# A change to a kernel

A Trainium2 kernel in Tile for eight cores. Each change is traced through the code before it is run; then its result is given, and at the end why.

## The inputs

From the reference program:

~~~python
kernel_name = 'mk_adj_preln_d2_adj_r2_79a6ce'
~~~

The reference program's inputs, by name, type and shape, before any split over the cores:

~~~text
x: bfloat16 [4096, 128]
adj: bfloat16 [4096, 4096]
L0_gnn_W0: bfloat16 [128, 128]
L0_gnn_b0: bfloat16 [128]
L0_gnn_W1: bfloat16 [128, 128]
L0_gnn_b1: bfloat16 [128]
L1_gnn_W: bfloat16 [128, 128]
L1_gnn_b: bfloat16 [128]
~~~

## The kernel

This version passes the check below.

~~~python
import numpy as np
import concourse.bass as bass
from concourse import mybir
from concourse.masks import make_identity
BF = mybir.dt.bfloat16
F32 = mybir.dt.float32
I32 = mybir.dt.int32
ALU = mybir.AluOpType
ACTF = mybir.ActivationFunctionType
AX = mybir.AxisListType.X
XY = mybir.AxisListType.XY
ET = mybir.EngineType
GROUPS = [list(range(8))]
N, E, P, R, T = 4096, 128, 128, 8, 4
OWN = N // R
W1 = 130
HO = 256
NW = 2 * W1
SCALE = 1.0 / float(E) ** 0.5
EPS = 1e-5
SAFE = 50.0
def input_shard_spec():
    row = ("core_a", "core_b", "hbm")
    return {"x": (row, None), "adj": (row, None)}
def kernel(tc, ins, outs):
    nc = tc.nc
    x, adj, out = ins["x"], ins["adj"], outs[0]
    V, S, PE, G, SP = nc.vector, nc.scalar, nc.tensor, nc.gpsimd, nc.sync
    with (
        tc.tile_pool(name="sb", bufs=1) as sb,
        tc.tile_pool(name="wk", bufs=4) as wk,
        tc.tile_pool(name="wx", bufs=3) as wx,
        tc.tile_pool(name="wm", bufs=7) as wm,
        tc.tile_pool(name="pa", bufs=2, space=bass.MemoryType.PSUM) as pa,
        tc.tile_pool(name="pt", bufs=2, space=bass.MemoryType.PSUM) as pt,
        tc.tile_pool(name="pg", bufs=1, space=bass.MemoryType.PSUM) as pg,
    ):
        hT = [[sb.tile([P, HO], BF, name=f"hT{l}{h}") for h in range(2)] for l in range(2)]
        nat = [[sb.tile([P, NW], BF, name=f"nat{l}{h}") for h in range(2)] for l in range(2)]
        hTall = [[sb.tile([P, R, HO], BF, name=f"hTall{l}{h}") for h in range(2)] for l in range(2)]
        natall = [[sb.tile([P, R, NW], BF, name=f"natall{l}{h}") for h in range(2)] for l in range(2)]
        hs = [sb.tile([P, 2 * E], BF, name=f"hs{h}") for h in range(2)]
        hsall = [sb.tile([P, R, 2 * E], BF, name=f"hsall{h}") for h in range(2)]
        res = [sb.tile([P, 2 * E], BF, name=f"res{h}") for h in range(2)]
        resall = [sb.tile([P, R, 2 * E], BF, name=f"resall{h}") for h in range(2)]
        fl = sb.tile([P, 2], F32, name="fl")
        fla = sb.tile([P, R, 2], F32, name="fla")
        fb = sb.tile([P, 2], F32, name="fb")
        fba = sb.tile([P, R, 2], F32, name="fba")
        fm = sb.tile([P, 2], F32, name="fm")
        fma = sb.tile([P, R, 2], F32, name="fma")
        shared = [t[:] for t in (*hTall[0], *hTall[1], *natall[0], *natall[1], *hsall, *resall, fla, fba, fma)]
        with (
            tc.collective(replica_groups=GROUPS, shared_outs=shared, sems=15) as cc,
            tc.manual_schedule(engines={ET.PE, ET.DVE, ET.Activation, ET.Pool, ET.SP}),
        ):
            free = list(cc.sems)
            def gather(dst, src):
                sem = free.pop(0)
                inc = cc.remote_dma_broadcast_einops(dst, src, remote_sem=sem, repeat="R p f -> S p R f")
                cc.wait_inc(sem, inc, acquire=[dst])
            def own_nat(l, t):
                return nat[l][t // 2][:, (t % 2) * W1:(t % 2) * W1 + E]
            x_sb = sb.tile([P, T, E], BF, name="x_sb")
            adjn = [sb.tile([P, T, 512], BF, name=f"adjn{r}") for r in range(R)]
            def load_adj(r):
                return SP.dma_start(out=adjn[r][:], in_=adj[:, r * 512:(r + 1) * 512].rearrange("(p t) j -> p t j", t=T))
            SP.dma_start(out=x_sb[:], in_=x[:, :].rearrange("(p t) e -> p t e", t=T))
            for r in range(3):
                load_adj(r)
            warm = sb.tile([P, 512], BF, name="warm")
            V.memset(warm[:], 0.0)
            ident = sb.tile([P, P], BF, name="ident")
            make_identity(nc, ident[:])
            mhalf = sb.tile([P, T], F32, name="mhalf")
            G.memset(mhalf[:], -0.5)
            for l in range(2):
                for h in range(2):
                    G.memset(nat[l][h][:].rearrange("p (t w) -> p t w", w=W1)[:, :, E:W1], 1.0)
            ones = sb.tile([P, P], BF, name="ones")
            G.memset(ones[:], 1.0)
            ones32 = sb.tile([P, P], F32, name="ones32")
            G.memset(ones32[:], 1.0)
            pw_ = pt.tile([P, 512], F32, name="tp")
            for _ in range(8):
                PE.matmul(pw_[:], lhsT=warm[:, 0:P], rhs=warm[:], start=True, stop=True, skip_group_check=True)
            mv = [wk.tile([P, 2, 2], F32, name="mv") for h in range(2)]
            rs = [wk.tile([P, 2], F32, name="rs") for h in range(2)]
            u0 = [wk.tile([P, E], F32, name="u") for t in range(T)]
            n2 = sb.tile([P, 8], F32, name="n2")
            sts = [wk.tile([P, 6], F32, name="st") for t in range(T)]
            def stats(t):
                V.bn_stats(sts[t][:], x_sb[:, t, :])
            def aggr(t):
                V.bn_aggr(mv[t // 2][:, t % 2, :], sts[t][:])
            def rstd(h):
                V.tensor_scalar(rs[h][:], mv[h][:, :, 1], EPS, None, op0=ALU.add)
                G.tensor_tensor(rs[h][:], rs[h][:], mhalf[:, 0:2], op=ALU.pow)
            def hT_own(h, ev):
                ph = pa.tile([P, 1024], BF, name="att")
                for k in range(2):
                    PE.transpose(ph[:, k * P:(k + 1) * P], own_nat(0, 2 * h + k), ident[:])
                e = ev(hT[0][h][:], ph[:, 0:HO])
                gather(hTall[0][h][:], hT[0][h][:])
                return e
            adjT = [sb.tile([P, 2, T, OWN], BF, name=f"adjT{q}") for q in range(4)]
            mskT = [sb.tile([P, 2, T, OWN], BF, name=f"mskT{q}") for q in range(4)]
            def transpose_half(r, tp, ev, early=False):
                    q, r2 = divmod(r, 2)
                    ps = pa.tile([P, 1024], BF, name="att") if early else pt.tile([P, 1024], BF, name="tp")
                    for t2 in range(2):
                        for t in range(T):
                            src = adjn[r][:, t, :].rearrange("p (c s) -> p s c", s=T)[:, 2 * tp + t2, :]
                            PE.transpose(ps[:, t2 * 512 + t * P:t2 * 512 + (t + 1) * P], src, ident[:])
                    o = adjT[q][:, r2, 2 * tp:2 * tp + 2, :].rearrange("p t i -> p (t i)")
                    return lambda: ev(o, ps[:])
            def masks(r, halves=(0, 1)):
                q, r2 = divmod(r, 2)
                for tp in halves:
                    o = adjT[q][:, r2, 2 * tp:2 * tp + 2, :].rearrange("p t i -> p (t i)")
                    V.tensor_scalar(mskT[q][:, r2, 2 * tp:2 * tp + 2, :].rearrange("p t i -> p (t i)"), o, 0.0, None, op0=ALU.is_gt)
            for t in range(3):
                stats(t)
            aggr(0)
            stats(3)
            aggr(1)
            rstd(0)
            aggr(2)
            aggr(3)
            rstd(1)
            for t in range(2):
                V.tensor_scalar(u0[t][:], x_sb[:, t, :], mv[0][:, t, 0:1], 0.0, op0=ALU.subtract, op1=ALU.max)
            nmr = wk.tile([P, 2], F32, name="nmr")
            for t in range(2):
                V.tensor_scalar(own_nat(0, t), u0[t][:], rs[0][:, t:t + 1], None, op0=ALU.mult)
            V.scalar_tensor_tensor(nmr[:], mv[1][:, :, 0], -1.0, rs[1][:], op0=ALU.mult, op1=ALU.mult)
            for t in range(2):
                S.activation(own_nat(0, 2 + t), x_sb[:, 2 + t, :], ACTF.Relu, bias=nmr[:, t:t + 1], scale=rs[1][:, t:t + 1])
            e0 = transpose_half(0, 0, V.tensor_copy)
            hT_own(0, V.tensor_copy)
            e0()
            e0 = transpose_half(0, 1, S.copy)
            last = hT_own(1, S.copy)
            e0()
            for h in range(2):
                gather(natall[0][h][:], nat[0][h][:])
            wn = sb.tile([P, 3, E], BF, name="wn")
            brow = sb.tile([1, 3, E], BF, name="brow")
            names = (("L0_gnn_W0", "L0_gnn_b0"), ("L0_gnn_W1", "L0_gnn_b1"), ("L1_gnn_W", "L1_gnn_b"))
            for r in range(3, R):
                d = load_adj(r)
                if r == 3:
                    tc.add_manual_dep(d.ins, last.ins.name, mybir.DependencyInfo(mybir.DependencyClass.Sync, mybir.DependencyReason.DATA), reason="exchange first")
                    for k, (w, b) in enumerate(names):
                        SP.dma_start(out=wn[:, k, :], in_=ins[w][:, :])
                        SP.dma_start(out=brow[:, k, :], in_=ins[b][:].unsqueeze(0))
            for h in range(2):
                G.tensor_tensor(n2[:, 4 + 2 * h:6 + 2 * h], rs[h][:], rs[h][:], op=ALU.mult)
                G.tensor_tensor(n2[:, 4 + 2 * h:6 + 2 * h], n2[:, 4 + 2 * h:6 + 2 * h], mv[h][:, :, 1], op=ALU.mult)
            G.tensor_scalar(n2[:, 4:8], n2[:, 4:8], float(E), None, op0=ALU.mult)
            nz = sb.tile([P, T], F32, name="nz")
            V.tensor_scalar(nz[:], adjn[0][:, :, 0], 0.0, None, op0=ALU.not_equal)
            V.tensor_reduce(fl[:, 0:1], nz[:], axis=AX, op=ALU.add)
            e0 = transpose_half(1, 0, V.tensor_copy, True)
            e1 = transpose_half(1, 1, S.copy, True)
            masks(0, (0,))
            e0()
            masks(0, (1,))
            e1()
            masks(1)
            WT = sb.tile([P, 3, E], BF, name="WT")
            bT = sb.tile([P, 3], F32, name="bT")
            ident32 = sb.tile([P, P], F32, name="ident32")
            bB = sb.tile([P, E], F32, name="bB")
            def weights():
                pw = pt.tile([P, 1024], BF, name="tp")
                for k in range(3):
                    PE.transpose(pw[:, k * E:(k + 1) * E], wn[:, k, :], ident[:])
                S.copy(WT[:].rearrange("p k e -> p (k e)"), pw[:, 0:3 * E])
                pb = pt.tile([P, 512], F32, name="tp")
                for k in range(3):
                    PE.matmul(pb[:, k:k + 1], lhsT=brow[0:1, k, :], rhs=ones[0:1, 0:1], start=True, stop=True, skip_group_check=True)
                PE.matmul(pb[:, 128:256], lhsT=ones[0:1, :], rhs=brow[0:1, 2, :], start=True, stop=True, skip_group_check=True)
                V.tensor_copy(bT[:], pb[:, 0:3])
                V.tensor_copy(bB[:], pb[:, 128:256])
                G.tensor_copy(ident32[:], ident[:])
            def own_sums(l, dst, ts):
                pS = pt.tile([P, 512], F32, name="tp")
                for t in ts:
                    PE.matmul(pS[:, 0:1], lhsT=own_nat(l, t), rhs=ones[:, 0:1], start=(t == ts[0]), stop=(t == ts[-1]), skip_group_check=True)
                V.tensor_copy(dst, pS[:, 0:1])
            bc = {}
            def counts():
                own_sums(0, fl[:, 1:2], range(T))
                gather(fla[:], fl[:])
            def bounds_a():
                V.memset(fb[:], 0.0)
                po = pt.tile([P, 512], F32, name="tp")
                for h in range(2):
                    PE.matmul(po[:, h * 256:(h + 1) * 256], lhsT=WT[:, 0, :], rhs=hT[0][h][:], start=True, stop=True, skip_group_check=True)
                bc["sq"] = sq = wk.tile([P, 512], BF, name="sq")
                S.activation(sq[:], po[:], ACTF.Square, bias=bT[:, 0:1])
            def bounds_b():
                pS = pt.tile([P, 512], F32, name="tp")
                for t in range(T):
                    PE.matmul(pS[:, t:t + 1], lhsT=bc["sq"][:, t * P:(t + 1) * P], rhs=ones[:, 0:1], start=True, stop=True, skip_group_check=True)
                V.tensor_copy(n2[:, 0:4], pS[:, 0:4])
                V.tensor_reduce(fb[:, 0:1], n2[:], axis=AX, op=ALU.max)
                gather(fba[:], fb[:])
            rk = nc.inline_tensor(np.repeat(np.arange(8, dtype=np.float32)[:, None] * OWN, P, 1), name="rkoff")
            pidf = sb.tile([P, 1], F32, name="pidf")
            iota_i = sb.tile([P, T], F32, name="iota_i")
            def rowids():
                pid = G.partition_id()
                G.dma_start(out=pidf[:], in_=rk[bass.ds(pid, 1), :].rearrange("o p -> p o"))
                G.iota(iota_i[:], pattern=[[1, T]], base=0, channel_multiplier=T, allow_small_or_imprecise_dtypes=True)
            alpha = sb.tile([P, T], F32, name="alpha")
            oma = sb.tile([P, T], F32, name="oma")
            dOma = sb.tile([P, T, P], BF, name="dOma")
            dAl = sb.tile([P, T, P], BF, name="dAl")
            nf = sb.tile([P, 1], F32, name="nf")
            gi = sb.tile([P, T], F32, name="gi")
            unsafe = sb.tile([1, 1], I32, name="unsafe")
            safe = sb.tile([1, 1], F32, name="safe")
            sc = sb.tile([P, 1], F32, name="sc")
            mg = sb.tile([P, 2], F32, name="mg")
            mm = sb.tile([1, 1], F32, name="mm")
            def mixing_a():
                V.tensor_reduce(mg[:, 1:2], fla[:, :, 0], axis=AX, op=ALU.add)
                means_a(0)
            def mixing_b():
                pn = pt.tile([P, 512], F32, name="tp")
                PE.matmul(pn[:, 0:1], lhsT=ones32[:], rhs=mg[:, 1:2], start=True, stop=True, skip_group_check=True)
                V.tensor_copy(nf[:], pn[:, 0:1])
                V.tensor_scalar(gi[:], iota_i[:], pidf[:], nf[:], op0=ALU.add, op1=ALU.is_ge)
                G.tensor_scalar(alpha[:], gi[:], 0.5, None, op0=ALU.mult)
                G.tensor_scalar(oma[:], gi[:], -0.5, 1.0, op0=ALU.mult, op1=ALU.add)
                for t in range(T):
                    G.tensor_scalar(dOma[:, t, :], ident[:], oma[:, t:t + 1], None, op0=ALU.mult)
                    G.tensor_scalar(dAl[:, t, :], ident[:], alpha[:, t:t + 1], None, op0=ALU.mult)
            def safety_a():
                V.tensor_reduce(mg[:, 0:1], fba[:, :, 0], axis=AX, op=ALU.max)
            def safety_b():
                pn = pt.tile([P, 512], F32, name="tp")
                PE.matmul(pn[0:1, 128:256], lhsT=mg[:, 0:1], rhs=ident32[:], start=True, stop=True, skip_group_check=True)
                V.tensor_reduce(mm[:], pn[0:1, 128:256], axis=AX, op=ALU.max)
                V.tensor_scalar(safe[:], mm[:], SAFE / SCALE, None, op0=ALU.is_le)
                G.tensor_scalar(unsafe[:], safe[:], -1.0, 1.0, op0=ALU.mult, op1=ALU.add)
            def safety_c():
                pn = pt.tile([P, 512], F32, name="tp")
                PE.matmul(pn[:, 0:1], lhsT=ones32[0:1, :], rhs=safe[0:1, 0:1], start=True, stop=True, skip_group_check=True)
                V.tensor_copy(sc[:], pn[:, 0:1])
            def guard(h):
                V.tensor_scalar(hTo[h][:], hT[1][h][:], sc[:], None, op0=ALU.mult)
            s8 = [sb.tile([P, 2], F32, name=f"s8{l}") for l in range(2)]
            Sbc = [sb.tile([P, E], F32, name=f"Sbc{l}") for l in range(2)]
            dS = [sb.tile([P, P], F32, name=f"dS{l}") for l in range(2)]
            def means_a(l):
                V.tensor_reduce(s8[l][:, 0:1], fla[:, :, 1] if l == 0 else fma[:], axis=AX if l == 0 else XY, op=ALU.add)
                V.tensor_scalar(dS[l][:], ident[:], s8[l][:, 0:1], None, op0=ALU.mult)
            def means_b(l):
                pS = pt.tile([P, 512], F32, name="tp")
                PE.matmul(pS[:, 0:P], lhsT=ones32[:], rhs=dS[l][:], start=True, stop=True, skip_group_check=True)
                V.tensor_scalar(Sbc[l][:], pS[:, 0:P], 0.5 / N, None, op0=ALU.mult)
            agg = [None, None]
            hTo = [sb.tile([P, HO], BF, name=f"hTo{h}") for h in range(2)]
            def att_exp(u):
                l, ih, chunks, msk, first, final = u["d"]
                ps = pa.tile([P, 1024], F32, name="att")
                for k, (r, tj) in enumerate(chunks):
                    PE.matmul(ps[:, k * 256:(k + 1) * 256], lhsT=hTall[l][tj // 2][:, r, (tj % 2) * P:(tj % 2 + 1) * P], rhs=hT[0][ih][:] if l == 0 else hTo[ih][:], start=True, stop=True, skip_group_check=True)
                u["ex"] = wx.tile([P, 1024], BF, name="ex")
                S.activation(u["ex"][:], ps[:], ACTF.Exp, scale=SCALE)
            def mul(u):
                l, ih, chunks, msk, first, final = u["d"]
                u["em"] = wm.tile([P, 1024], BF, name="em")
                pat = "p (a b i) -> p a b i" if len(msk.shape) == 4 else "p (a i) -> p a i"
                kw = dict(a=2, b=2) if len(msk.shape) == 4 else dict(a=4)
                V.tensor_tensor(u["em"][:].rearrange(pat, **kw), u["ex"][:].rearrange(pat, **kw), msk, op=ALU.mult)
            def agg_mm(u):
                l, ih, chunks, msk, first, final = u["d"]
                if first:
                    agg[ih] = pg.tile([P, 512], F32, name=f"agg{ih}")
                for k, (r, tj) in enumerate(chunks):
                    rhs = natall[l][tj // 2][:, r, (tj % 2) * W1:(tj % 2) * W1 + E + 1]
                    for t2 in range(2):
                        PE.matmul(agg[ih][:, t2 * 256:t2 * 256 + E + 1], lhsT=u["em"][:, k * 256 + t2 * P:k * 256 + (t2 + 1) * P], rhs=rhs, start=(first and k == 0 and t2 == 0), stop=(final and k == 3), skip_group_check=True)
            def rank_unit(l, ih, r, first, final):
                q, r2 = divmod(r, 2)
                return {"d": (l, ih, [(r, t) for t in range(T)], mskT[q][:, r2, :, ih * 256:(ih + 1) * 256], first, final)}
            def pair_unit(l, ih, q, jh, first, final):
                return {"d": (l, ih, [(2 * q + r2, 2 * jh + k) for r2 in range(2) for k in range(2)], mskT[q][:, :, 2 * jh:2 * jh + 2, ih * 256:(ih + 1) * 256], first, final)}
            def stream(units, lag, now, mid, post):
                masked = done = 0
                for n, u in enumerate(units):
                    att_exp(u)
                    for f in mid[n]:
                        f()
                    while masked < n + (n in now):
                        mul(units[masked])
                        masked += 1
                    while done < masked and done <= n - lag(done):
                        agg_mm(units[done])
                        done += 1
                    for f in post[n]:
                        f()
                for k in range(masked, len(units)):
                    mul(units[k])
                for k in range(done, len(units)):
                    agg_mm(units[k])
            zz = sb.tile([P, T], F32, name="zz")
            za = sb.tile([P, T], F32, name="za")
            Gx = sb.tile([P, T, E], F32, name="Gx")
            x1 = sb.tile([P, T, E], F32, name="x1")
            x1b = sb.tile([P, T, E], F32, name="x1b")
            def sums_of(h):
                return agg[h][:].rearrange("p (t w) -> p t w", w=256)[:, :, E]
            def ratio(c, h, first):
                hsl = slice(2 * h, 2 * h + 2)
                den = wk.tile([P, 2], F32, name="den")
                c["ra"] = wk.tile([P, 2], F32, name="ra")
                V.tensor_scalar(den[:], sums_of(h), 0.5, None, op0=ALU.max)
                if first:
                    V.tensor_scalar(zz[:, hsl], sums_of(h), 0.0, None, op0=ALU.is_equal)
                V.reciprocal(c["ra"][:], den[:])
                if not first:
                    V.tensor_tensor(c["ra"][:], alpha[:, hsl], c["ra"][:], op=ALU.mult)
            def chain0(h):
                c = {}
                def s1():
                    pv = c["pv"] = pt.tile([P, 512], F32, name="tp")
                    for k in range(2):
                        t = 2 * h + k
                        PE.matmul(pv[:, k * P:(k + 1) * P], lhsT=own_nat(0, t), rhs=dOma[:, t, :], start=(k == 0), stop=False, skip_group_check=True)
                    ratio(c, h, True)
                    for k in range(2):
                        t = 2 * h + k
                        U = wk.tile([P, E], BF, name="U")
                        dra = wk.tile([P, P], BF, name="dra")
                        V.scalar_tensor_tensor(U[:], Sbc[0][:], zz[:, t:t + 1], agg[h][:, k * 256:k * 256 + E], op0=ALU.mult, op1=ALU.add)
                        V.tensor_scalar(dra[:], dAl[:, t, :], c["ra"][:, k:k + 1], None, op0=ALU.mult)
                        c[k] = (U, dra)
                def s2():
                    pv = c["pv"]
                    for k in range(2):
                        PE.matmul(pv[:, k * P:(k + 1) * P], lhsT=c[k][0][:], rhs=c[k][1][:], start=False, stop=True, skip_group_check=True)
                    c["vT"] = wk.tile([P, 256], BF, name="vT")
                    V.tensor_copy(c["vT"][:], pv[:, 0:256])
                def s3():
                    po = pt.tile([P, 512], F32, name="tp")
                    PE.matmul(po[:, 0:256], lhsT=WT[:, 0, :], rhs=c["vT"][:], start=True, stop=True, skip_group_check=True)
                    V.tensor_scalar(hT[1][h][:], po[:, 0:256], bT[:, 0:1], 0.0, op0=ALU.add, op1=ALU.max)
                    gather(hTall[1][h][:], hT[1][h][:])
                def s4():
                    po = pt.tile([P, 512], F32, name="tp")
                    for k in range(2):
                        o = po[:, k * E:(k + 1) * E]
                        PE.matmul(o, lhsT=ones[0:1, :], rhs=brow[0:1, 1, :], start=True, stop=False, skip_group_check=True)
                        PE.matmul(o, lhsT=hT[1][h][:, k * P:(k + 1) * P], rhs=WT[:, 1, :], start=False, stop=True, skip_group_check=True)
                    V.tensor_copy(nat[1][h][:].rearrange("p (t w) -> p t w", w=W1)[:, :, 0:E], po[:, 0:256].rearrange("p (t w) -> p t w", w=E))
                    gather(natall[1][h][:], nat[1][h][:])
                def s5():
                    own_sums(1, fm[:, h:h + 1], (2 * h, 2 * h + 1))
                return s1, s2, s3, s4, s5
            def own_terms(h):
                for t in (2 * h, 2 * h + 1):
                    G.tensor_scalar(Gx[:, t, :], own_nat(1, t), oma[:, t:t + 1], None, op0=ALU.mult)
            def lone_terms():
                G.tensor_tensor(za[:], zz[:], gi[:], op=ALU.mult)
                for t in range(T):
                    zs = wk.tile([P, E], F32, name="zs")
                    G.tensor_scalar(zs[:], Sbc[1][:], za[:, t:t + 1], None, op0=ALU.mult)
                    G.tensor_tensor(Gx[:, t, :], Gx[:, t, :], zs[:], op=ALU.add)
            deg2 = sb.tile([P, T, 2], F32, name="deg2")
            deg = sb.tile([P, T], F32, name="deg")
            dis = sb.tile([P, T], F32, name="dis")
            def degree_add(a, b, t):
                G.tensor_tensor(adjn[a][:, t, :], adjn[a][:, t, :], adjn[b][:, t, :], op=ALU.add)
            def degree(k, t):
                junk = wk.tile([P, 512], BF, name="junk")
                V.tensor_scalar(junk[:], adjn[4 * k][:, t, :], 1.0, 0.0, op0=ALU.mult, op1=ALU.add, accum_out=deg2[:, t, k:k + 1])
            def degree_end():
                V.tensor_reduce(deg[:], deg2[:], axis=AX, op=ALU.add)
                V.tensor_scalar(deg[:], deg[:], 1.0, None, op0=ALU.add)
                G.tensor_tensor(dis[:], deg[:], mhalf[:], op=ALU.pow)
            def chain1(h):
                c = {}
                hsl = slice(2 * h, 2 * h + 2)
                def s1():
                    ratio(c, h, False)
                    for k in range(2):
                        V.scalar_tensor_tensor(x1[:, 2 * h + k, :], agg[h][:, k * 256:k * 256 + E], c["ra"][:, k:k + 1], Gx[:, 2 * h + k, :], op0=ALU.mult, op1=ALU.add)
                    for k in range(2):
                        t = 2 * h + k
                        V.scalar_tensor_tensor(x1[:, t, :], x1[:, t, :], 0.0, x_sb[:, t, :], op0=ALU.max, op1=ALU.add)
                def s2():
                    m = c["m"] = wk.tile([P, 2, 2], F32, name="mv")
                    st = [wk.tile([P, 6], F32, name="st") for k in range(2)]
                    for k in range(2):
                        V.bn_stats(st[k][:], x1[:, 2 * h + k, :])
                    for k in range(2):
                        V.bn_aggr(m[:, k, :], st[k][:])
                    r_ = c["r"] = wk.tile([P, 2], F32, name="rs")
                    V.scalar_tensor_tensor(r_[:], m[:, :, 1], EPS, deg[:, hsl], op0=ALU.add, op1=ALU.mult)
                    G.tensor_tensor(r_[:], r_[:], mhalf[:, 0:2], op=ALU.pow)
                    c["u"] = []
                    for k in range(2):
                        u = wk.tile([P, E], F32, name="u")
                        V.tensor_scalar(u[:], x1[:, 2 * h + k, :], m[:, k, 0:1], 0.0, op0=ALU.subtract, op1=ALU.max)
                        c["u"].append(u)
                def s3():
                    for k in range(2):
                        V.tensor_scalar(hs[h][:, k * E:(k + 1) * E], c["u"][k][:], c["r"][:, k:k + 1], None, op0=ALU.mult)
                    gather(hsall[h][:], hs[h][:])
                    G.tensor_tensor(x1b[:, hsl, :], x1[:, hsl, :], bB[:].unsqueeze(1).to_broadcast([P, 2, E]), op=ALU.add)
                return s1, s2, s3
            units = [pair_unit(0, 0, 0, 0, True, False), pair_unit(0, 1, 0, 0, True, False), pair_unit(0, 0, 0, 1, False, False), pair_unit(0, 1, 0, 1, False, False)]
            units += [rank_unit(0, 0, 2, False, False), rank_unit(0, 1, 2, False, False)]
            units += [rank_unit(0, 0, r, False, r == 7) for r in range(3, R)]
            units += [rank_unit(0, 1, r, False, r == 7) for r in range(3, R)]
            units += [pair_unit(1, 0, q, 0, q == 0, False) for q in range(4)]
            units += [pair_unit(1, 1, q, 0, q == 0, False) for q in range(2)]
            units += [pair_unit(1, 0, q, 1, False, q == 3) for q in range(4)]
            units += [pair_unit(1, 1, q, 0, False, False) for q in range(2, 4)]
            units += [pair_unit(1, 1, q, 1, False, q == 3) for q in range(4)]
            A, B, C, D = chain0(0), chain0(1), chain1(0), chain1(1)
            mid = {n: [] for n in range(len(units))}
            post = {n: [] for n in range(len(units))}
            def add_degree(n, a, b, *ts):
                post[n] += [lambda t=t: degree_add(a, b, t) for t in ts]
            tr = {1: 2, 5: 3, 6: 4, 7: 5, 8: 6, 9: 7}
            for n, r in tr.items():
                mid[n] += [lambda r=r: transpose_half(r, 0, S.copy)()]
                post[n] += [lambda r=r: transpose_half(r, 1, V.tensor_copy)(), lambda r=r: masks(r)]
            for n in range(4):
                add_degree(n, 0, 1, n)
            post[2] += [counts]
            post[2] += [rowids]
            post[3] += [mixing_a]
            post[4] += [mixing_b, lambda: means_b(0)]
            mid[10] += [weights]
            post[10] += [bounds_a]
            mid[11] += [bounds_b]
            add_degree(6, 2, 3, 0, 1)
            add_degree(7, 2, 3, 2, 3)
            add_degree(8, 4, 5, 0, 1)
            add_degree(9, 4, 5, 2, 3)
            add_degree(10, 6, 7, 0, 1)
            add_degree(11, 6, 7, 2, 3)
            post[12] += [A[0]]
            mid[13] += [A[1], safety_a]
            mid[14] += [A[2]]
            post[14] += [A[3]]
            mid[15] += [safety_b]
            post[15] += [A[4], safety_c, lambda: guard(0)]
            add_degree(15, 0, 2, 0, 1)
            add_degree(16, 0, 2, 2, 3)
            post[17] += [B[0]]
            mid[18] += [B[1]]
            mid[19] += [B[2]]
            post[19] += [B[3], lambda: guard(1)]
            post[20] += [B[4], lambda: gather(fma[:], fm[:])]
            add_degree(20, 4, 6, 0, 1)
            add_degree(21, 4, 6, 2, 3)
            post[21] += [lambda: own_terms(0), lambda: own_terms(1)]
            for t in range(T):
                post[20 + t] += [lambda t=t: degree(0, t)]
                post[22 + t] += [lambda t=t: degree(1, t)]
            mid[23] += [lambda: means_a(1)]
            mid[24] += [lambda: means_b(1)]
            post[24] += [lone_terms]
            post[25] += [degree_end]
            post[27] += [C[0]]
            post[28] += [C[1]]
            post[29] += [C[2]]
            stream(units, lambda m: 2 if m in (5, 6, 7, 8, 9, 10, 14, 15, 24, 25) else 3, set(tr), mid, post)
            for f in D:
                f()
            go = [pg.tile([P, 512], F32, name=f"agg{h}") for h in range(2)]
            ov = out[:, :].rearrange("(r p t) e -> p r t e", p=P, t=T)
            def gcn(ih, jh):
                first = jh == 0
                if ih == jh:
                    for k in range(2):
                        PE.matmul(go[ih][:, k * P:(k + 1) * P], lhsT=hs[ih][:, k * E:(k + 1) * E], rhs=ident[:], start=(first and k == 0), stop=False, skip_group_check=True)
                for r in range(R):
                    for k in range(2):
                        q, r2 = divmod(r, 2)
                        PE.matmul(go[ih][:, 0:256], lhsT=hsall[jh][:, r, k * E:(k + 1) * E], rhs=adjT[q][:, r2, 2 * jh + k, ih * 256:(ih + 1) * 256], start=(first and ih != jh and r == 0 and k == 0), stop=(jh == 1 and r == 7 and k == 1), skip_group_check=True)
            gcn(0, 0)
            gcn(1, 0)
            keep = pt.tile([P, 512], F32, name="tp")
            for _ in range(18):
                PE.matmul(keep[:, 0:256], lhsT=ident[:], rhs=hs[0][:], start=True, stop=True, skip_group_check=True)
            gT = [wk.tile([P, 256], BF, name="vT") for _ in range(2)]
            def finish(ih):
                fo = pt.tile([P, 512], F32, name="tp")
                for k in range(2):
                    PE.matmul(fo[:, k * E:(k + 1) * E], lhsT=gT[ih][:, k * P:(k + 1) * P], rhs=WT[:, 2, :], start=True, stop=True, skip_group_check=True)
                for k in range(2):
                    t = 2 * ih + k
                    V.scalar_tensor_tensor(res[ih][:, k * E:(k + 1) * E], fo[:, k * E:(k + 1) * E], dis[:, t:t + 1], x1b[:, t, :], op0=ALU.mult, op1=ALU.add)
                gather(resall[ih][:], res[ih][:])
                SP.dma_start(out=ov[:, :, 2 * ih:2 * ih + 2, :], in_=resall[ih][:].rearrange("p r (t e) -> p r t e", t=2))
            gcn(0, 1)
            S.copy(gT[0][:], go[0][:, 0:256])
            gcn(1, 1)
            finish(0)
            S.copy(gT[1][:], go[1][:, 0:256])
            finish(1)
~~~

## The check

Each version is built for the chip and then run in the instruction-level simulator with its race detector on. The run must end, and the outputs must be finite and agree with the reference within bounds. A version can fail by a data race, a semaphore race, a deadlock, NaN or inf, wrong values, a read of memory that it has not written, or a refusal by the build. The simulator fills memory that was never written with NaN and refuses most reads of bytes that still belong to an earlier tile. Tile gives a tile its slot at its first write; tiles of one tag take their slots in the order in which the code first writes them, while other ready work may be reordered; a deadlock over slots is found when the kernel is built.

## Change 1, to the kernel above

~~~diff
--- before.py
+++ after.py
@@ -43,15 +43,13 @@
         hsall = [sb.tile([P, R, 2 * E], BF, name=f"hsall{h}") for h in range(2)]
         res = [sb.tile([P, 2 * E], BF, name=f"res{h}") for h in range(2)]
         resall = [sb.tile([P, R, 2 * E], BF, name=f"resall{h}") for h in range(2)]
-        fl = sb.tile([P, 2], F32, name="fl")
-        fla = sb.tile([P, R, 2], F32, name="fla")
-        fb = sb.tile([P, 2], F32, name="fb")
-        fba = sb.tile([P, R, 2], F32, name="fba")
+        fl = sb.tile([P, 4], F32, name="fl")
+        fla = sb.tile([P, R, 4], F32, name="fla")
         fm = sb.tile([P, 2], F32, name="fm")
         fma = sb.tile([P, R, 2], F32, name="fma")
-        shared = [t[:] for t in (*hTall[0], *hTall[1], *natall[0], *natall[1], *hsall, *resall, fla, fba, fma)]
+        shared = [t[:] for t in (*hTall[0], *hTall[1], *natall[0], *natall[1], *hsall, *resall, fla, fma)]
         with (
-            tc.collective(replica_groups=GROUPS, shared_outs=shared, sems=15) as cc,
+            tc.collective(replica_groups=GROUPS, shared_outs=shared, sems=14) as cc,
             tc.manual_schedule(engines={ET.PE, ET.DVE, ET.Activation, ET.Pool, ET.SP}),
         ):
             free = list(cc.sems)
@@ -147,13 +145,13 @@
             wn = sb.tile([P, 3, E], BF, name="wn")
             brow = sb.tile([1, 3, E], BF, name="brow")
             names = (("L0_gnn_W0", "L0_gnn_b0"), ("L0_gnn_W1", "L0_gnn_b1"), ("L1_gnn_W", "L1_gnn_b"))
+            order = [(wn[:, k, :], ins[w][:, :]) for k, (w, b) in enumerate(names)] + [(brow[:, k, :], ins[b][:].unsqueeze(0)) for k, (w, b) in enumerate(names)]
+            for k, (o, i) in enumerate(order):
+                d = SP.dma_start(out=o, in_=i)
+                if k == 0:
+                    tc.add_manual_dep(d.ins, last.ins.name, mybir.DependencyInfo(mybir.DependencyClass.Sync, mybir.DependencyReason.DATA), reason="exchange first")
             for r in range(3, R):
-                d = load_adj(r)
-                if r == 3:
-                    tc.add_manual_dep(d.ins, last.ins.name, mybir.DependencyInfo(mybir.DependencyClass.Sync, mybir.DependencyReason.DATA), reason="exchange first")
-                    for k, (w, b) in enumerate(names):
-                        SP.dma_start(out=wn[:, k, :], in_=ins[w][:, :])
-                        SP.dma_start(out=brow[:, k, :], in_=ins[b][:].unsqueeze(0))
+                load_adj(r)
             for h in range(2):
                 G.tensor_tensor(n2[:, 4 + 2 * h:6 + 2 * h], rs[h][:], rs[h][:], op=ALU.mult)
                 G.tensor_tensor(n2[:, 4 + 2 * h:6 + 2 * h], n2[:, 4 + 2 * h:6 + 2 * h], mv[h][:, :, 1], op=ALU.mult)
@@ -190,23 +188,23 @@
                     PE.matmul(pS[:, 0:1], lhsT=own_nat(l, t), rhs=ones[:, 0:1], start=(t == ts[0]), stop=(t == ts[-1]), skip_group_check=True)
                 V.tensor_copy(dst, pS[:, 0:1])
             bc = {}
-            def counts():
-                own_sums(0, fl[:, 1:2], range(T))
-                gather(fla[:], fl[:])
             def bounds_a():
-                V.memset(fb[:], 0.0)
                 po = pt.tile([P, 512], F32, name="tp")
                 for h in range(2):
                     PE.matmul(po[:, h * 256:(h + 1) * 256], lhsT=WT[:, 0, :], rhs=hT[0][h][:], start=True, stop=True, skip_group_check=True)
                 bc["sq"] = sq = wk.tile([P, 512], BF, name="sq")
                 S.activation(sq[:], po[:], ACTF.Square, bias=bT[:, 0:1])
             def bounds_b():
+                V.memset(fl[:, 3:4], 0.0)
                 pS = pt.tile([P, 512], F32, name="tp")
                 for t in range(T):
-                    PE.matmul(pS[:, t:t + 1], lhsT=bc["sq"][:, t * P:(t + 1) * P], rhs=ones[:, 0:1], start=True, stop=True, skip_group_check=True)
-                V.tensor_copy(n2[:, 0:4], pS[:, 0:4])
-                V.tensor_reduce(fb[:, 0:1], n2[:], axis=AX, op=ALU.max)
-                gather(fba[:], fb[:])
+                    PE.matmul(pS[:, 0:1], lhsT=own_nat(0, t), rhs=ones[:, 0:1], start=(t == 0), stop=(t == T - 1), skip_group_check=True)
+                for t in range(T):
+                    PE.matmul(pS[:, 4 + t:5 + t], lhsT=bc["sq"][:, t * P:(t + 1) * P], rhs=ones[:, 0:1], start=True, stop=True, skip_group_check=True)
+                V.tensor_copy(fl[:, 1:2], pS[:, 0:1])
+                V.tensor_copy(n2[:, 0:4], pS[:, 4:8])
+                V.tensor_reduce(fl[:, 2:3], n2[:], axis=AX, op=ALU.max)
+                gather(fla[:], fl[:])
             rk = nc.inline_tensor(np.repeat(np.arange(8, dtype=np.float32)[:, None] * OWN, P, 1), name="rkoff")
             pidf = sb.tile([P, 1], F32, name="pidf")
             iota_i = sb.tile([P, T], F32, name="iota_i")
@@ -227,25 +225,22 @@
             mm = sb.tile([1, 1], F32, name="mm")
             def mixing_a():
                 V.tensor_reduce(mg[:, 1:2], fla[:, :, 0], axis=AX, op=ALU.add)
+                V.tensor_reduce(mg[:, 0:1], fla[:, :, 2], axis=AX, op=ALU.max)
                 means_a(0)
             def mixing_b():
                 pn = pt.tile([P, 512], F32, name="tp")
                 PE.matmul(pn[:, 0:1], lhsT=ones32[:], rhs=mg[:, 1:2], start=True, stop=True, skip_group_check=True)
+                PE.matmul(pn[0:1, 128:256], lhsT=mg[:, 0:1], rhs=ident32[:], start=True, stop=True, skip_group_check=True)
                 V.tensor_copy(nf[:], pn[:, 0:1])
+                V.tensor_reduce(mm[:], pn[0:1, 128:256], axis=AX, op=ALU.max)
                 V.tensor_scalar(gi[:], iota_i[:], pidf[:], nf[:], op0=ALU.add, op1=ALU.is_ge)
-                G.tensor_scalar(alpha[:], gi[:], 0.5, None, op0=ALU.mult)
-                G.tensor_scalar(oma[:], gi[:], -0.5, 1.0, op0=ALU.mult, op1=ALU.add)
+                V.tensor_scalar(safe[:], mm[:], SAFE / SCALE, None, op0=ALU.is_le)
+                V.tensor_scalar(alpha[:], gi[:], 0.5, None, op0=ALU.mult)
+                V.tensor_scalar(oma[:], gi[:], -0.5, 1.0, op0=ALU.mult, op1=ALU.add)
+                G.tensor_scalar(unsafe[:], safe[:], -1.0, 1.0, op0=ALU.mult, op1=ALU.add)
                 for t in range(T):
+                    V.tensor_scalar(dAl[:, t, :], ident[:], alpha[:, t:t + 1], None, op0=ALU.mult)
                     G.tensor_scalar(dOma[:, t, :], ident[:], oma[:, t:t + 1], None, op0=ALU.mult)
-                    G.tensor_scalar(dAl[:, t, :], ident[:], alpha[:, t:t + 1], None, op0=ALU.mult)
-            def safety_a():
-                V.tensor_reduce(mg[:, 0:1], fba[:, :, 0], axis=AX, op=ALU.max)
-            def safety_b():
-                pn = pt.tile([P, 512], F32, name="tp")
-                PE.matmul(pn[0:1, 128:256], lhsT=mg[:, 0:1], rhs=ident32[:], start=True, stop=True, skip_group_check=True)
-                V.tensor_reduce(mm[:], pn[0:1, 128:256], axis=AX, op=ALU.max)
-                V.tensor_scalar(safe[:], mm[:], SAFE / SCALE, None, op0=ALU.is_le)
-                G.tensor_scalar(unsafe[:], safe[:], -1.0, 1.0, op0=ALU.mult, op1=ALU.add)
             def safety_c():
                 pn = pt.tile([P, 512], F32, name="tp")
                 PE.matmul(pn[:, 0:1], lhsT=ones32[0:1, :], rhs=safe[0:1, 0:1], start=True, stop=True, skip_group_check=True)
@@ -382,7 +377,6 @@
             def degree_end():
                 V.tensor_reduce(deg[:], deg2[:], axis=AX, op=ALU.add)
                 V.tensor_scalar(deg[:], deg[:], 1.0, None, op0=ALU.add)
-                G.tensor_tensor(dis[:], deg[:], mhalf[:], op=ALU.pow)
             def chain1(h):
                 c = {}
                 hsl = slice(2 * h, 2 * h + 2)
@@ -434,56 +428,55 @@
                 post[n] += [lambda r=r: transpose_half(r, 1, V.tensor_copy)(), lambda r=r: masks(r)]
             for n in range(4):
                 add_degree(n, 0, 1, n)
-            post[2] += [counts]
             post[2] += [rowids]
-            post[3] += [mixing_a]
-            post[4] += [mixing_b, lambda: means_b(0)]
-            mid[10] += [weights]
-            post[10] += [bounds_a]
-            mid[11] += [bounds_b]
+            post[4] += [weights, bounds_a]
+            mid[5].insert(0, bounds_b)
             add_degree(6, 2, 3, 0, 1)
             add_degree(7, 2, 3, 2, 3)
             add_degree(8, 4, 5, 0, 1)
             add_degree(9, 4, 5, 2, 3)
-            add_degree(10, 6, 7, 0, 1)
-            add_degree(11, 6, 7, 2, 3)
+            post[9] += [mixing_a]
+            post[10] += [mixing_b]
+            add_degree(10, 6, 7, 0)
+            mid[11] += [safety_c, lambda: means_b(0)]
+            add_degree(11, 6, 7, 1, 2)
+            add_degree(12, 6, 7, 3)
             post[12] += [A[0]]
-            mid[13] += [A[1], safety_a]
-            mid[14] += [A[2]]
-            post[14] += [A[3]]
-            mid[15] += [safety_b]
-            post[15] += [A[4], safety_c, lambda: guard(0)]
-            add_degree(15, 0, 2, 0, 1)
-            add_degree(16, 0, 2, 2, 3)
+            mid[14] += [A[1]]
+            mid[15] += [A[2], lambda: guard(0)]
+            post[15] += [A[3], A[4], lambda: own_terms(0)]
             post[17] += [B[0]]
-            mid[18] += [B[1]]
-            mid[19] += [B[2]]
-            post[19] += [B[3], lambda: guard(1)]
-            post[20] += [B[4], lambda: gather(fma[:], fm[:])]
-            add_degree(20, 4, 6, 0, 1)
-            add_degree(21, 4, 6, 2, 3)
-            post[21] += [lambda: own_terms(0), lambda: own_terms(1)]
+            add_degree(17, 0, 2, 0, 1)
+            mid[19] += [B[1]]
+            mid[20] += [B[2], lambda: guard(1)]
+            post[20] += [B[3]]
+            mid[21] += [B[4], lambda: gather(fma[:], fm[:])]
+            add_degree(21, 0, 2, 2, 3)
+            post[21] += [lambda: own_terms(1)]
+            add_degree(22, 4, 6, 0, 1)
+            add_degree(23, 4, 6, 2, 3)
             for t in range(T):
-                post[20 + t] += [lambda t=t: degree(0, t)]
-                post[22 + t] += [lambda t=t: degree(1, t)]
-            mid[23] += [lambda: means_a(1)]
-            mid[24] += [lambda: means_b(1)]
-            post[24] += [lone_terms]
-            post[25] += [degree_end]
+                post[21 + t] += [lambda t=t: degree(0, t)]
+                post[23 + t] += [lambda t=t: degree(1, t)]
+            mid[24] += [lambda: means_a(1)]
+            mid[25] += [lambda: means_b(1)]
+            post[25] += [lone_terms]
+            post[26] += [degree_end]
             post[27] += [C[0]]
             post[28] += [C[1]]
             post[29] += [C[2]]
             stream(units, lambda m: 2 if m in (5, 6, 7, 8, 9, 10, 14, 15, 24, 25) else 3, set(tr), mid, post)
             for f in D:
                 f()
+            G.tensor_tensor(dis[:], deg[:], mhalf[:], op=ALU.pow)
             go = [pg.tile([P, 512], F32, name=f"agg{h}") for h in range(2)]
             ov = out[:, :].rearrange("(r p t) e -> p r t e", p=P, t=T)
-            def gcn(ih, jh):
+            def gcn(ih, jh, ranks=range(R)):
                 first = jh == 0
-                if ih == jh:
+                if ih == jh and 0 in ranks:
                     for k in range(2):
                         PE.matmul(go[ih][:, k * P:(k + 1) * P], lhsT=hs[ih][:, k * E:(k + 1) * E], rhs=ident[:], start=(first and k == 0), stop=False, skip_group_check=True)
-                for r in range(R):
+                for r in ranks:
                     for k in range(2):
                         q, r2 = divmod(r, 2)
                         PE.matmul(go[ih][:, 0:256], lhsT=hsall[jh][:, r, k * E:(k + 1) * E], rhs=adjT[q][:, r2, 2 * jh + k, ih * 256:(ih + 1) * 256], start=(first and ih != jh and r == 0 and k == 0), stop=(jh == 1 and r == 7 and k == 1), skip_group_check=True)
@@ -504,7 +497,8 @@
                 SP.dma_start(out=ov[:, :, 2 * ih:2 * ih + 2, :], in_=resall[ih][:].rearrange("p r (t e) -> p r t e", t=2))
             gcn(0, 1)
             S.copy(gT[0][:], go[0][:, 0:256])
-            gcn(1, 1)
+            gcn(1, 1, range(3))
             finish(0)
+            gcn(1, 1, range(3, R))
             S.copy(gT[1][:], go[1][:, 0:256])
             finish(1)
~~~

### Trace

1. The diff, hunk by hunk.
- `fl` becomes [P, 4] and `fla` [P, R, 4]. `fb` and `fba` go, `shared` loses `fba`, and `sems` goes from 15 to 14.
- Weight and bias DMAs into `wn` and `brow` move ahead of `load_adj(3..7)`. The manual dependency on `last` moves to the first of them.
- `counts` goes. `bounds_b` now writes `fl[:, 1:4]`, uses one `tp` bank at columns 0 and 4 to 7, and gathers `fla`.
- `mixing_a` and `mixing_b` absorb `safety_a` and `safety_b`. `alpha`, `oma` and `dAl` move to DVE.
- The `dis` pow moves after `D`.
- The `mid`/`post` tables are rescheduled, including `weights`, chains A and B, `guard`, `own_terms` and the degree work.
- `gcn` takes `ranks`, and `gcn(1, 1)` is split around `finish(0)`.

2. Semaphores: do 14 suffice for the pops of `free`? The gathers are `hTall[0]` 2, `natall[0]` 2, `fla` 1, `hTall[1]` 2, `natall[1]` 2, `fma` 1, `hsall` 2 and `resall` 2. That makes 14, so `free.pop(0)` never empties and each gather has its own semaphore.

3. Is all of `fl` written before `gather(fla[:], fl[:])`? Column 0 comes from `V.tensor_reduce(fl[:, 0:1], nz[:], ...)`, column 1 from `V.tensor_copy(fl[:, 1:2], pS[:, 0:1])`, column 2 from the max over `n2[:]`, and column 3 from `V.memset(fl[:, 3:4], 0.0)`. The max reads `n2` columns 0:4 from `pS[:, 4:8]` and 4:8 from the earlier GpSimd work. All four columns are written.

4. PSUM in `bounds_b`: could the later `start=True` matmuls damage column 0? The Trainium skill's PSUM page says `first_mm` clears written bits over the bank, not the data. The four-matmul group on column 0 ends at t=3 before the first `pS[:, 4 + t:5 + t]` matmul, so its sum stays. Columns 4 to 7 are single matmuls. `mixing_b` likewise places two single matmuls in one bank, at column 0 and at 128:256. Nothing accumulates after either clear.

5. Early `weights`: it runs in `post[4]`, before `bounds_a` there, and `bounds_b` is first in `mid[5]`. `WT`, `bT`, `bB` and `ident32` therefore precede their readers. `bc["sq"]` is set in `post[4]` and read at n=5. The `tp` tag has two slots; `pw`, `pb`, `po` and `pS` are each evacuated by instructions written right after them, so no slot cycle closes here.

6. Mixing: `mixing_a` in `post[9]` follows the gather at n=5 and writes `mg[:, 0:1]`, `mg[:, 1:2]` and `dS[0]`. `mixing_b` in `post[10]` reads `mg`, `ident32` and the row ids from `post[2]`. It writes `mm`, then `safe`. `safety_c` in `mid[11]` reads `safe` and writes `sc`, and `means_b(0)` reads `dS[0]`. `A[0]` in `post[12]` reads `Sbc[0]`, `dOma` and `dAl` after all of these. GpSimd operands are SBUF only here.

7. Unit indices are needed for the chains. Pair units of layer 0 take 0 to 3, rank 2 takes 4 and 5, `rank_unit(0, 0, 3..7)` takes 6 to 10, and `rank_unit(0, 1, 3..7)` takes 11 to 15. In layer 1, `pair_unit(1, 0, q, 0)` takes 16 to 19, `pair_unit(1, 1, 0..1, 0)` takes 20 and 21, `pair_unit(1, 0, q, 1)` 22 to 25, `pair_unit(1, 1, 2..3, 0)` 26 and 27, and the last four 28 to 31.

8. Are the aggregates complete for `A[0]` and `B[0]`? Unit 10 has lag 2; at n=12, `masked` reaches 12 and `10 <= 12 - 2`, so it is summed before `post[12]`. Unit 15 has lag 2 and is summed at n=17, before `post[17]`. `pv` lives from `post[12]` to `mid[14]`, and for B from `post[17]` to `mid[19]`, with no other `tp` tile opened in between.

9. Does `hTo[0]` exist for unit 16? `mid[15] += [A[2], lambda: guard(0)]` writes `hT[1][0]`, then `hTo[0]`, at trip 15. `att_exp(units[16])` opens trip 16, after that write.

10. Does `hTo[1]` exist for unit 20? The table now says `mid[20] += [B[2], lambda: guard(1)]`. In `stream` the body of a trip is `att_exp(u)` first, then `for f in mid[n]: f()`. Unit 20 is `pair_unit(1, 1, 0, 0, True, False)`, so l=1 and ih=1, and `att_exp` passes `rhs=hT[0][ih][:] if l == 0 else hTo[ih][:]`, which is `hTo[1][:]`. The four score matmuls of unit 20 are thus written before `guard(1)`.

11. Does anything else write `hTo[1]` earlier? Its only writer is `V.tensor_scalar(hTo[h][:], hT[1][h][:], sc[:], None, op0=ALU.mult)` in `guard`, called once with h=1. Even `hT[1][1]` is first written by `B[2]`, in the same `mid[20]`. Before the change, `post[19]` called `guard(1)`, one trip earlier. Dependencies follow program order, so the later write can only be held behind the read as a WAR; PE is also under `manual_schedule`. All 128 partitions by 256 bf16 columns of `hTo[1]` are unwritten at this read. The tile has no slot yet, as a slot is given at the first write.

12. The rest, briefly. `degree(0, 0)` in `post[21]` follows the 0+2 adds of n=17, and t=2,3 are added earlier in `post[21]` than they are read. `degree(1, 3)` precedes `degree_end` in `post[26]`. `fma` is gathered in `mid[21]` and read in `mid[24]`. `dis` is written before `finish`. The split `gcn(1, 1)` visits ranks 0 to 2, then 3 to 7, with stop only at r=7, and `finish(0)` touches another bank.

13. Weighing: one fault is found. At n=20 the matmuls read `hTo[1]` before its only write, on every schedule. The forecast is a read of memory never written, whether flagged while tracing or in the simulator; NaN would be only its consequence.

Verdict before the run: it reads memory that it has not written, or goes out of bounds (chance of passing: 3 in 100).

### Result

The version read memory that it had not written, or went out of bounds.

~~~text
concourse.bass_interp.WorkerFailure: Worker process crashed during simulation: 2 (exit code 1), 4 (exit code 1), 5 (exit code 1), 6 (exit code 1), 7 (exit code 1)
Worker 2 raised RuntimeError: Attempt to read data for sbuf tensor hTo1_333 (id: 95) accessed memory that's uninitialized
(The other workers' errors are in this exception's `raised`, and on stderr.)
~~~

## Trying a fix

Steps 10 and 11 found this fault: worker 2's uninitialized `hTo1_333` (id 95) is `hTo[1]`, read by unit 20. A repair must put `guard(1)` before that trip; `B[2]`, which writes its input `hT[1][1]`, must move too. `post[19]` follows `B[1]` and supplies both.

~~~diff
--- before.py
+++ after.py
@@ -449,5 +449,5 @@
             add_degree(17, 0, 2, 0, 1)
             mid[19] += [B[1]]
-            mid[20] += [B[2], lambda: guard(1)]
+            post[19] += [B[2], lambda: guard(1)]
             post[20] += [B[3]]
             mid[21] += [B[4], lambda: gather(fma[:], fm[:])]
~~~

`B[1]` in `mid[19]` writes `vT`; `post[19]` then writes `hT[1][1]` and `hTo[1]` before `att_exp` of unit 20. `sc` dates from `mid[11]`. `B[3]` stays in `post[20]` and the semaphore count stays 14. The `tp` order is `pv`, then `po`, each evacuated, so two slots serve. The remaining risk is a second fault in the wide reschedule that the first read hid; unit indices, degree sums and the split `gcn` show none. Chance of passing: 89 in 100.

The patched version passed the check.

The run confirms that `hTo[1]` is filled before unit 20 reads it and that the wider reschedule holds; the patched version was not run on a chip. The patch cures the fault. It gives up the move of `guard(1)` to trip 20 and half a trip of the delay of `B[2]`, so both now stand ahead of unit 20's score matmuls. By the same written order, `mid[19]`, after `B[1]`, would also put both writes before the read (not run).

## Why change 1 failed

The rule that decides the case is the call order in `stream`: a trip writes `att_exp(u)` first, then its `mid` list, then the multiplies and sums that are due, then its `post` list. Dependencies are taken in that written order. Before the change, `B[2]` in `mid[19]` and `guard(1)` in `post[19]` both preceded trip 20.

A chip would be harmed too, by the code: the matmuls would take whatever bytes lie in SBUF, and `Exp` of those scores would enter `agg[1]` (not run).

The trace in hindsight. The forecast was right. The deciding steps, 10 and 11, hold. Recounted: 14 gathers for 14 semaphores, unit 20 as the first reader of `hTo[1]`, and lag 2 for units 10 and 15 at trips 12 and 17 all hold. Step 13 left open "whether flagged while tracing or in the simulator"; the message settles it: simulation. The patched version leaves the lines of steps 2 to 6 and 12 untouched, and it passed with them.

To carry over. When a software-pipelined schedule moves a producer between per-trip lists, number the units and compare the producer's place, by trip and by list within the trip, with the place of its first reader: here a `mid` entry is written after its own trip's `att_exp`.
